# A change to a kernel

A Trainium2 kernel in Tile for eight cores. Each change is traced through the code before it is run; then its result is given, and at the end why.

## The inputs

From the reference program:

~~~python
kernel_name = 'mk_sandwich_d1_jaxref_r4_6669b2'
~~~

The reference program's inputs, by name, type and shape, before any split over the cores:

~~~text
L0_attn_x: bfloat16 [8, 512, 256]
L0_attn_w_q: bfloat16 [256, 1024]
L0_attn_w_kv: bfloat16 [256, 2048]
L0_attn_w_out: bfloat16 [1024, 256]
L0_attn_b_out: bfloat16 [256]
L0_attn_scale: bfloat16 [1, 16, 1, 1]
L0_ffn_w1_w: bfloat16 [1024, 256]
L0_ffn_w1_s: bfloat16 [1024]
L0_ffn_w2_w: bfloat16 [1024, 256]
L0_ffn_w2_s: bfloat16 [1024]
L0_ffn_h1_w: bfloat16 [1024, 1024]
L0_ffn_h1_s: bfloat16 [1024]
L0_ffn_h2_w: bfloat16 [1024, 1024]
L0_ffn_h2_s: bfloat16 [1024]
L0_ffn_w3_w: bfloat16 [256, 1024]
L0_ffn_w3_s: bfloat16 [256]
~~~

## The kernel

This version passes the check below.

~~~python
import concourse.bass as bass
from concourse import mybir
from concourse.masks import make_identity
AF = mybir.ActivationFunctionType
ALU = mybir.AluOpType
BF = mybir.dt.bfloat16
F32 = mybir.dt.float32
SHARD = ("core_a", "core_b", "hbm")
ALL = [list(range(8))]
PSUM = bass.MemoryType.PSUM
def input_shard_spec():
    return {
        "L0_attn_x": (SHARD, None, None),
        "L0_ffn_w1_w": (SHARD, None),
        "L0_ffn_w2_w": (SHARD, None),
        "L0_ffn_h1_w": (SHARD, None),
        "L0_ffn_h2_w": (SHARD, None),
        "L0_ffn_w3_w": (None, SHARD),
    }
def kernel(tc, ins, outs):
    nc = tc.nc
    I = {k.replace("L0_", ""): v[tuple(slice(None) for _ in v.shape)] for k, v in ins.items()}
    out = outs[0]
    from contextlib import ExitStack
    with ExitStack() as ctx:
        cst = ctx.enter_context(tc.tile_pool(name="cst", bufs=1))
        x_sb = cst.tile([128, 4, 256], BF, name="x_sb")
        nc.sync.dma_start(out=x_sb[:], in_=I["attn_x"][0].rearrange("(t p) d -> p t d", p=128))
        wq = cst.tile([128, 2, 1024], BF, name="wq")
        wk = cst.tile([128, 2, 1024], BF, name="wk")
        wv = cst.tile([128, 2, 1024], BF, name="wv")
        wq_d = I["attn_w_q"].rearrange("(k p) n -> p k n", p=128)
        wkv_d = I["attn_w_kv"].rearrange("(k p) n -> p k n", p=128)
        nc.sync.dma_start(out=wq[:, :, 0:512], in_=wq_d[:, :, 0:512])
        nc.sync.dma_start(out=wk[:, :, 0:512], in_=wkv_d[:, :, 0:512])
        raw12 = cst.tile([128, 512], BF, name="raw12")
        rawh1 = cst.tile([128, 1024], BF, name="rawh1")
        rawh2 = cst.tile([128, 1024], BF, name="rawh2")
        raw3 = cst.tile([128, 2, 128], BF, name="raw3")
        nc.scalar.dma_start(out=raw12[:, 0:256], in_=I["ffn_w1_w"])
        nc.scalar.dma_start(out=raw12[:, 256:512], in_=I["ffn_w2_w"])
        nc.scalar.dma_start(out=rawh1[:], in_=I["ffn_h1_w"])
        scl = cst.tile([128, 16], BF, name="scl")
        nc.gpsimd.dma_start(out=scl[:], in_=I["attn_scale"].rearrange("a h b c -> (a b c) h").to_broadcast([128, 16]))
        srow = cst.tile([34, 128], BF, name="srow")
        for n, nm in enumerate(("w1_s", "w2_s", "h1_s", "h2_s")):
            nc.gpsimd.dma_start(out=srow[n * 8:n * 8 + 8, :], in_=I["ffn_" + nm].rearrange("(a p) -> a p", p=128))
        nc.gpsimd.dma_start(out=srow[32:34, :], in_=I["ffn_w3_s"].rearrange("(a p) -> a p", p=128))
        nc.sync.dma_start(out=wv[:, :, 0:512], in_=wkv_d[:, :, 1024:1536])
        nc.sync.dma_start(out=wv[:, :, 512:1024], in_=wkv_d[:, :, 1536:2048])
        nc.sync.dma_start(out=rawh2[:], in_=I["ffn_h2_w"])
        nc.sync.dma_start(out=raw3[:], in_=I["ffn_w3_w"].rearrange("(a p) i -> p a i", p=128))
        nc.sync.dma_start(out=wq[:, :, 512:1024], in_=wq_d[:, :, 512:1024])
        nc.sync.dma_start(out=wk[:, :, 512:1024], in_=wkv_d[:, :, 512:1024])
        wo = cst.tile([128, 8, 256], BF, name="wo")
        nc.sync.dma_start(out=wo[:], in_=I["attn_w_out"].rearrange("(k p) n -> p k n", p=128))
        bo = cst.tile([128, 256], BF, name="bo")
        nc.gpsimd.memset(bo[:], 0.0)
        nc.sync.dma_start(out=bo[0:1, :], in_=I["attn_b_out"].rearrange("(a n) -> a n", a=1))
        ident = cst.tile([128, 128], BF, name="ident")
        make_identity(nc, ident[:])
        sel2 = cst.tile([128, 2], BF, name="sel2")
        nc.vector.memset(sel2[:], 0.0)
        nc.vector.memset(sel2[0:64, 0:1], 1.0)
        nc.vector.memset(sel2[64:128, 1:2], 1.0)
        ones1 = cst.tile([128, 128], BF, name="ones1")
        nc.vector.memset(ones1[:], 1.0)
        selT = cst.tile([128, 4, 128], BF, name="selT")
        for b in range(4):
            nc.vector.tensor_copy(out=selT[:, b, :].rearrange("p (h d) -> p h d", d=64), in_=ident[:, 2 * b:2 * b + 2].unsqueeze(2).to_broadcast([128, 2, 64]))
        rbs = [cst.tile([128, 4, 128], BF, name=f"rb{i}") for i in range(2)]
        for t in rbs:
            nc.gpsimd.memset(t[:], 0.0)
        nhalf = cst.tile([128, 4], F32, name="nhalf")
        nc.vector.memset(nhalf[:], -0.5)
        V = cst.tile([128, 4, 16, 65], BF, name="V")
        nc.vector.memset(V[:, :, :, 64:65], 1.0)
        nc.scalar.preload_act_table_set("natural_log_exp_and_others")
        G1 = cst.tile([128, 8, 512], BF, name="G1")
        G2 = cst.tile([128, 8, 1024], BF, name="G2")
        G3 = cst.tile([128, 8, 1280], BF, name="G3")
        qk = ctx.enter_context(tc.tile_pool(name="qk", bufs=1))
        wrk = ctx.enter_context(tc.tile_pool(name="wrk", bufs=2))
        sml = ctx.enter_context(tc.tile_pool(name="sml", bufs=4))
        def allgather(dst, src):
            with tc.collective(replica_groups=ALL, shared_outs=[dst[:]], sems=1) as cc:
                cc.remote_dma_broadcast_einops(dst[:], src[:], remote_sem=cc.sems[0], repeat="R p f -> S p R f")
                cc.wait_inc(cc.sems[0], 16, acquire=[dst[:]])
        OT = [qk.tile([128, 512], BF, name=f"OT{p}") for p in range(8)]
        with tc.tile_pool(name="ps", bufs=2, space=PSUM) as ps:
            mv = sml.tile([128, 4, 2], F32, name="mv")
            for t in range(4):
                st = sml.tile([128, 6], F32, name="st")
                nc.vector.bn_stats(out=st[:], in_=x_sb[:, t, :])
                nc.vector.bn_aggr(out=mv[:, t, :], in_=st[:])
            rs = sml.tile([128, 4], F32, name="rs")
            nc.vector.tensor_scalar(out=rs[:], in0=mv[:, :, 1], scalar1=1e-5, scalar2=None, op0=ALU.add)
            nc.scalar.activation(rs[:], rs[:], AF.Ln)
            nc.scalar.activation(rs[:], rs[:], AF.Exp, scale=-0.5)
            xn = wrk.tile([128, 4, 256], BF, name="xn", bufs=1)
            xnT = cst.tile([128, 2, 512], BF, name="xnT")
            for t in range(4):
                nc.vector.tensor_scalar(out=xn[:, t, :], in0=x_sb[:, t, :], scalar1=mv[:, t, 0:1], scalar2=rs[:, t:t + 1], op0=ALU.subtract, op1=ALU.mult)
            tp = ps.tile([128, 2, 512], BF, name="tpx", tag="pj")
            for t in range(4):
                for k in range(2):
                    nc.tensor.transpose(tp[:, k, t * 128:(t + 1) * 128], xn[:, t, k * 128:(k + 1) * 128], ident[:])
            nc.vector.tensor_copy(out=xnT[:], in_=tp[:])
            esc = cst.tile([128, 16], F32, name="esc")
            nc.scalar.activation(esc[:], scl[:], AF.Exp)
            nc.vector.tensor_scalar(out=esc[:], in0=esc[:], scalar1=1024.0, scalar2=None, op0=ALU.mult)
            qh, kh = [None] * 8, [None] * 8
            def group(g):
                raws = {}
                sqs = {}
                for a, w in ((0, wq), (1, wk)):
                    for pp in range(2):
                        p = 2 * g + pp
                        pt = ps.tile([128, 512], F32, name="pt", tag="pj")
                        for k in range(2):
                            nc.tensor.matmul(pt[:], lhsT=w[:, k, p * 128:(p + 1) * 128], rhs=xnT[:, k, :], start=(k == 0), stop=(k == 1))
                        raw = wrk.tile([128, 512], BF, name="raw", bufs=8)
                        nc.scalar.copy(raw[:], pt[:])
                        raws[a, pp] = raw
                        sq = wrk.tile([128, 512], BF, name="sq", bufs=4)
                        nc.gpsimd.tensor_tensor(out=sq[:], in0=raw[:], in1=raw[:], op=ALU.mult)
                        sqs[a, pp] = sq
                ss = ps.tile([128, 4, 8], F32, name="ss", tag="pj")
                for a in range(2):
                    for pp in range(2):
                        c = a * 4 + pp * 2
                        for t in range(4):
                            nc.tensor.matmul(ss[:, t, c:c + 2], lhsT=sqs[a, pp][:, t * 128:(t + 1) * 128], rhs=sel2[:], start=True, stop=True)
                sm = sml.tile([128, 4, 8], F32, name="sm")
                nc.vector.tensor_scalar(out=sm[:], in0=ss[:], scalar1=1e-24, scalar2=None, op0=ALU.max)
                nc.scalar.activation(sm[:], sm[:], AF.Ln, scale=float(2 ** 20))
                r = sml.tile([128, 4, 8], F32, name="r")
                nc.scalar.activation(r[:], sm[:], AF.Exp, scale=-0.5)
                rb = rbs[g % 2]
                e4 = esc[:, g * 4:(g + 1) * 4].unsqueeze(1).to_broadcast([128, 4, 4])
                nc.vector.tensor_tensor(out=rb[:, :, 0:4], in0=r[:, :, 0:4], in1=e4, op=ALU.mult)
                nc.vector.tensor_scalar(out=rb[:, :, 4:8], in0=r[:, :, 4:8], scalar1=1024.0, scalar2=None, op0=ALU.mult)
                tr = ps.tile([128, 512], BF, name="tr", tag="pj")
                for t in range(4):
                    nc.tensor.transpose(tr[:, t * 128:(t + 1) * 128], rb[:, t, :], ident[:])
                rT = sml.tile([128, 512], BF, name="rT", bufs=2)
                nc.vector.tensor_copy(out=rT[:], in_=tr[:])
                for pp in range(2):
                    for a, dst in ((0, qh), (1, kh)):
                        bc = ps.tile([128, 512], F32, name="bc", tag="pj")
                        nc.tensor.matmul(bc[:], lhsT=selT[:, a * 2 + pp, :], rhs=rT[:], start=True, stop=True)
                        d = qk.tile([128, 512], BF, name=f"h{a}_{2 * g + pp}")
                        nc.vector.tensor_tensor(out=d[:], in0=bc[:], in1=raws[a, pp][:], op=ALU.mult)
                        dst[2 * g + pp] = d
            def vproj(hh):
                for t in range(4):
                    pt = ps.tile([128, 512], F32, name="pt", tag="pj")
                    for k in range(2):
                        nc.tensor.matmul(pt[:], lhsT=xnT[:, k, t * 128:(t + 1) * 128], rhs=wv[:, k, hh * 512:(hh + 1) * 512], start=(k == 0), stop=(k == 1))
                    nc.vector.tensor_copy(out=V[:, t, hh * 8:(hh + 1) * 8, 0:64], in_=pt[:].rearrange("p (h d) -> p h d", d=64))
            def scores(p):
                PT = wrk.tile([128, 4, 2, 512], BF, name="PT")
                for j in range(4):
                    S = ps.tile([128, 2, 512], F32, name="S", tag="S")
                    for hh in range(2):
                        sl = slice(hh * 64, hh * 64 + 64)
                        nc.tensor.matmul(S[:, hh, :], lhsT=kh[p][sl, j * 128:(j + 1) * 128], rhs=qh[p][sl, :], start=True, stop=True)
                    nc.scalar.activation(PT[:, j, :, :], S[:], AF.Exp)
                return PT
            def av(p, PT):
                osb = wrk.tile([128, 4, 128], BF, name="osb")
                for hh in range(2):
                    O = ps.tile([128, 4, 65], F32, name="O", tag="O")
                    for t in range(4):
                        for j in range(4):
                            nc.tensor.matmul(O[:, t, :], lhsT=PT[:, j, hh, t * 128:(t + 1) * 128], rhs=V[:, j, 2 * p + hh, :], start=(j == 0), stop=(j == 3))
                    ri = sml.tile([128, 4, 1], F32, name="ri")
                    nc.vector.reciprocal(out=ri[:], in_=O[:, :, 64:65])
                    nc.vector.tensor_tensor(out=osb[:, :, hh * 64:hh * 64 + 64], in0=O[:, :, 0:64], in1=ri[:].to_broadcast([128, 4, 64]), op=ALU.mult)
                tp = ps.tile([128, 512], BF, name="tpo", tag="pj")
                for t in range(4):
                    nc.tensor.transpose(tp[:, t * 128:(t + 1) * 128], osb[:, t, :], ident[:])
                nc.vector.tensor_copy(out=OT[p][:], in_=tp[:])
            group(0)
            loc1 = cst.tile([128, 512], BF, name="loc1")
            loc2 = cst.tile([128, 1024], BF, name="loc2")
            loc3 = cst.tile([128, 1280], BF, name="loc3")
            scol = cst.tile([128, 34], F32, name="scol")
            def tblocks(dst, blocks):
                tw = ps.tile([128, 1024], BF, name="tw", tag="pj")
                n = len(blocks)
                for b, src in enumerate(blocks):
                    nc.tensor.transpose(tw[:, b * 128:(b + 1) * 128], src, ident[:])
                nc.vector.tensor_copy(out=dst, in_=tw[:, 0:n * 128])
            tblocks(loc1[:], [raw12[:, b * 128:(b + 1) * 128] for b in range(4)])
            allgather(G1, loc1)
            tblocks(loc2[:], [rawh1[:, b * 128:(b + 1) * 128] for b in range(8)])
            allgather(G2, loc2)
            ts = ps.tile([128, 34], BF, name="ts", tag="pj")
            nc.tensor.transpose(ts[:], srow[:], ident[0:34, 0:34])
            nc.vector.tensor_copy(out=scol[:], in_=ts[:])
            vproj(0)
            PT = scores(0)
            vproj(1)
            for a in range(2):
                nc.vector.tensor_scalar(out=raw3[:, a, :], in0=raw3[:, a, :], scalar1=scol[:, 32 + a:33 + a], scalar2=None, op0=ALU.mult)
            tblocks(loc3[:, 0:1024], [rawh2[:, b * 128:(b + 1) * 128] for b in range(8)])
            tblocks(loc3[:, 1024:1280], [raw3[:, a, :] for a in range(2)])
            allgather(G3, loc3)
            for p in range(8):
                if p < 7 and (p + 1) % 2 == 1:
                    nxt = scores(p + 1)
                    av(p, PT)
                    if p // 2 + 1 < 4:
                        group(p // 2 + 1)
                elif p < 7:
                    nxt = scores(p + 1)
                    av(p, PT)
                else:
                    av(p, PT)
                PT = nxt
        with tc.tile_pool(name="ps2", bufs=2, space=PSUM) as ps:
            x2 = cst.tile([128, 4, 256], F32, name="x2")
            xn2T = cst.tile([128, 2, 512], BF, name="xn2T")
            def ln_stats(src):
                st = sml.tile([128, 6], F32, name="st")
                m = sml.tile([128, 2], F32, name="m")
                nc.vector.bn_stats(out=st[:], in_=src)
                nc.vector.bn_aggr(out=m[:], in_=st[:])
                r = sml.tile([128, 1], F32, name="rst")
                nc.vector.tensor_scalar(out=r[:], in0=m[:, 1:2], scalar1=1e-5, scalar2=None, op0=ALU.add)
                nc.gpsimd.tensor_tensor(out=r[:], in0=r[:], in1=nhalf[:, 0:1], op=ALU.pow)
                return m, r
            def attn_out(t):
                y = ps.tile([128, 256], F32, name="y", tag="y")
                for p in range(8):
                    nc.tensor.matmul(y[:], lhsT=OT[p][:, t * 128:(t + 1) * 128], rhs=wo[:, p, :], start=(p == 0), stop=False)
                nc.tensor.matmul(y[:], lhsT=ones1[:], rhs=bo[:], start=False, stop=True)
                m, r = ln_stats(y[:])
                tmp = wrk.tile([128, 256], F32, name="tmp")
                nc.vector.tensor_scalar(out=tmp[:], in0=y[:], scalar1=m[:, 0:1], scalar2=r[:], op0=ALU.subtract, op1=ALU.mult)
                nc.vector.tensor_tensor(out=x2[:, t, :], in0=tmp[:], in1=x_sb[:, t, :], op=ALU.add)
                m, r = ln_stats(x2[:, t, :])
                xn = wrk.tile([128, 256], BF, name="xn2")
                nc.vector.tensor_scalar(out=xn[:], in0=x2[:, t, :], scalar1=m[:, 0:1], scalar2=r[:], op0=ALU.subtract, op1=ALU.mult)
                tp = ps.tile([128, 2, 128], BF, name="tp2", tag="y")
                for k in range(2):
                    nc.tensor.transpose(tp[:, k, :], xn[:, k * 128:(k + 1) * 128], ident[:])
                nc.scalar.copy(xn2T[:, :, t * 128:(t + 1) * 128], tp[:])
            h = [[[cst.tile([128, 256], BF, name=f"h{l}_{c}_{m}") for m in range(8)] for c in range(2)] for l in range(3)]
            def w12(c):
                cs = slice(c * 256, (c + 1) * 256)
                for m in range(8):
                    z1 = ps.tile([128, 256], F32, name="z1", tag="z")
                    z2 = ps.tile([128, 256], F32, name="z2", tag="z2")
                    for k in range(2):
                        nc.tensor.matmul(z1[:], lhsT=G1[:, m, k * 128:(k + 1) * 128], rhs=xn2T[:, k, cs], start=(k == 0), stop=(k == 1))
                    for k in range(2):
                        nc.tensor.matmul(z2[:], lhsT=G1[:, m, 256 + k * 128:256 + (k + 1) * 128], rhs=xn2T[:, k, cs], start=(k == 0), stop=(k == 1))
                    s = wrk.tile([128, 256], F32, name="s")
                    nc.scalar.activation(s[:], z1[:], AF.Silu, scale=scol[:, m:m + 1])
                    nc.vector.scalar_tensor_tensor(out=h[0][c][m][:], in0=z2[:], scalar=scol[:, 8 + m:9 + m], in1=s[:], op0=ALU.mult, op1=ALU.mult)
            def hid(l, c):
                G = G2 if l == 1 else G3
                for m in range(8):
                    z = ps.tile([128, 256], F32, name="z", tag="z")
                    for k in range(8):
                        nc.tensor.matmul(z[:], lhsT=G[:, m, k * 128:(k + 1) * 128], rhs=h[l - 1][c][k][:], start=(k == 0), stop=(k == 7))
                    col = 8 + l * 8 + m
                    nc.scalar.activation(h[l][c][m][:], z[:], AF.Gelu, scale=scol[:, col:col + 1])
            fin = cst.tile([128, 4, 256], BF, name="fin")
            EV = [cst.tile([128, 8, 512], BF, name=f"EV{c}") for c in range(2)]
            def last(c):
                for tt in range(2):
                    t = 2 * c + tt
                    y = ps.tile([128, 256], F32, name="y3", tag="y")
                    for k in range(8):
                        nc.tensor.matmul(y[:], lhsT=h[2][c][k][:, tt * 128:(tt + 1) * 128], rhs=G3[:, k, 1024:1280], start=(k == 0), stop=(k == 7))
                    m, r = ln_stats(y[:])
                    tmp = wrk.tile([128, 256], F32, name="tmp")
                    nc.vector.tensor_scalar(out=tmp[:], in0=y[:], scalar1=m[:, 0:1], scalar2=r[:], op0=ALU.subtract, op1=ALU.mult)
                    nc.vector.tensor_tensor(out=fin[:, t, :], in0=tmp[:], in1=x2[:, t, :], op=ALU.add)
                src = fin[:, 2 * c:2 * c + 2, :].rearrange("p t d -> p (t d)")
                with tc.collective(replica_groups=ALL, shared_outs=[EV[c][:]], sems=1) as cc:
                    cc.remote_dma_broadcast_einops(EV[c][:], src, remote_sem=cc.sems[0], repeat="R p f -> S p R f")
                    cc.wait_inc(cc.sems[0], 16, acquire=[EV[c][:]])
                for r in range(8):
                    eng = nc.sync if r % 2 == 0 else nc.scalar
                    eng.dma_start(out=out[r, c * 256:(c + 1) * 256, :].rearrange("(t p) d -> p t d", p=128), in_=EV[c][:, r, :].rearrange("p (t d) -> p t d", d=256))
            for t in range(4):
                attn_out(t)
            w12(0)
            w12(1)
            hid(1, 0)
            hid(1, 1)
            hid(2, 0)
            last(0)
            hid(2, 1)
            last(1)
~~~

## The check

Each version is built for the chip and then run in the instruction-level simulator with its race detector on. The run must end, and the outputs must be finite and agree with the reference within bounds. A version can fail by a data race, a semaphore race, a deadlock, NaN or inf, wrong values, a read of memory that it has not written, or a refusal by the build. The simulator fills memory that was never written with NaN and refuses most reads of bytes that still belong to an earlier tile. Tile gives a tile its slot at its first write; tiles of one tag take their slots in the order in which the code first writes them, while other ready work may be reordered; a deadlock over slots is found when the kernel is built.

## Change 1, to the kernel above

~~~diff
--- before.py
+++ after.py
@@ -65,235 +65,296 @@
         nc.vector.memset(sel2[64:128, 1:2], 1.0)
         ones1 = cst.tile([128, 128], BF, name="ones1")
         nc.vector.memset(ones1[:], 1.0)
+        warm = cst.tile([128, 512], BF, name="warm")
+        nc.vector.memset(warm[:], 0.0)
+        nhalf = cst.tile([128, 4], F32, name="nhalf")
+        nc.vector.memset(nhalf[:], -0.5)
         selT = cst.tile([128, 4, 128], BF, name="selT")
         for b in range(4):
             nc.vector.tensor_copy(out=selT[:, b, :].rearrange("p (h d) -> p h d", d=64), in_=ident[:, 2 * b:2 * b + 2].unsqueeze(2).to_broadcast([128, 2, 64]))
         rbs = [cst.tile([128, 4, 128], BF, name=f"rb{i}") for i in range(2)]
         for t in rbs:
             nc.gpsimd.memset(t[:], 0.0)
-        nhalf = cst.tile([128, 4], F32, name="nhalf")
-        nc.vector.memset(nhalf[:], -0.5)
         V = cst.tile([128, 4, 16, 65], BF, name="V")
-        nc.vector.memset(V[:, :, :, 64:65], 1.0)
+        nc.gpsimd.memset(V[:, :, :, 64:65], 1.0)
         nc.scalar.preload_act_table_set("natural_log_exp_and_others")
         G1 = cst.tile([128, 8, 512], BF, name="G1")
         G2 = cst.tile([128, 8, 1024], BF, name="G2")
         G3 = cst.tile([128, 8, 1280], BF, name="G3")
+        loc1 = cst.tile([128, 512], BF, name="loc1")
+        loc2 = cst.tile([128, 1024], BF, name="loc2")
+        loc3 = cst.tile([128, 1280], BF, name="loc3")
+        scol = cst.tile([128, 34], F32, name="scol")
+        hs1 = cst.tile([128, 8], F32, name="hs1")
+        s12 = cst.tile([128, 8], F32, name="s12")
         qk = ctx.enter_context(tc.tile_pool(name="qk", bufs=1))
         wrk = ctx.enter_context(tc.tile_pool(name="wrk", bufs=2))
         sml = ctx.enter_context(tc.tile_pool(name="sml", bufs=4))
+        ps = ctx.enter_context(tc.tile_pool(name="ps", bufs=2, space=PSUM))
+        def pj(shape, dt, name):
+            return ps.tile(shape, dt, name=name, tag="pj", bufs=3)
         def allgather(dst, src):
             with tc.collective(replica_groups=ALL, shared_outs=[dst[:]], sems=1) as cc:
-                cc.remote_dma_broadcast_einops(dst[:], src[:], remote_sem=cc.sems[0], repeat="R p f -> S p R f")
+                cc.remote_dma_broadcast_einops(dst[:], src, remote_sem=cc.sems[0], repeat="R p f -> S p R f")
                 cc.wait_inc(cc.sems[0], 16, acquire=[dst[:]])
-        OT = [qk.tile([128, 512], BF, name=f"OT{p}") for p in range(8)]
-        with tc.tile_pool(name="ps", bufs=2, space=PSUM) as ps:
-            mv = sml.tile([128, 4, 2], F32, name="mv")
-            for t in range(4):
+        OT = [[qk.tile([128, 256], BF, name=f"OT{c}_{p}") for p in range(8)] for c in range(2)]
+        for i in range(6):
+            wps = ps.tile([128, 512], F32, name="wps", tag="O", bufs=1)
+            for _ in range(2):
+                nc.tensor.matmul(wps[:], lhsT=ones1[:], rhs=warm[:], start=True, stop=True)
+        mv = cst.tile([128, 4, 2], F32, name="mv")
+        xn = cst.tile([128, 4, 256], BF, name="xn")
+        xnT = cst.tile([128, 2, 512], BF, name="xnT")
+        for c in range(2):
+            for t in (2 * c, 2 * c + 1):
                 st = sml.tile([128, 6], F32, name="st")
                 nc.vector.bn_stats(out=st[:], in_=x_sb[:, t, :])
                 nc.vector.bn_aggr(out=mv[:, t, :], in_=st[:])
-            rs = sml.tile([128, 4], F32, name="rs")
-            nc.vector.tensor_scalar(out=rs[:], in0=mv[:, :, 1], scalar1=1e-5, scalar2=None, op0=ALU.add)
-            nc.scalar.activation(rs[:], rs[:], AF.Ln)
-            nc.scalar.activation(rs[:], rs[:], AF.Exp, scale=-0.5)
-            xn = wrk.tile([128, 4, 256], BF, name="xn", bufs=1)
-            xnT = cst.tile([128, 2, 512], BF, name="xnT")
+            for t in (2 * c, 2 * c + 1):
+                nc.vector.tensor_scalar(out=xn[:, t, :], in0=x_sb[:, t, :], scalar1=mv[:, t, 0:1], scalar2=None, op0=ALU.subtract)
+            tp = pj([128, 2, 256], BF, "tpx")
+            for t in range(2):
+                for k in range(2):
+                    nc.tensor.transpose(tp[:, k, t * 128:(t + 1) * 128], xn[:, 2 * c + t, k * 128:(k + 1) * 128], ident[:])
+            nc.scalar.copy(xnT[:, :, c * 256:(c + 1) * 256], tp[:])
+        var = cst.tile([128, 4, 1], F32, name="var")
+        nc.vector.tensor_scalar(out=var[:], in0=mv[:, :, 1:2], scalar1=1e-5, scalar2=None, op0=ALU.add)
+        irs2 = cst.tile([128, 4, 1], F32, name="irs2")
+        nc.vector.reciprocal(out=irs2[:], in_=var[:])
+        rs = cst.tile([128, 4, 1], F32, name="rs")
+        nc.scalar.activation(rs[:], var[:], AF.Ln)
+        nc.scalar.activation(rs[:], rs[:], AF.Exp, scale=-0.5)
+        esc = cst.tile([128, 16], F32, name="esc")
+        nc.scalar.activation(esc[:], scl[:], AF.Exp)
+        rsk = cst.tile([128, 4, 1], F32, name="rsk")
+        nc.vector.tensor_scalar(out=rsk[:], in0=rs[:], scalar1=1024.0, scalar2=None, op0=ALU.mult)
+        rse = cst.tile([128, 4, 16], F32, name="rse")
+        nc.vector.tensor_tensor(out=rse[:], in0=rsk[:].to_broadcast([128, 4, 16]), in1=esc[:].unsqueeze(1).to_broadcast([128, 4, 16]), op=ALU.mult)
+        raws, sqs, rTs = {}, {}, {}
+        qh, kh = [None] * 8, [None] * 8
+        def A(g):
+            for pp in range(2):
+                for a, w in ((0, wq), (1, wk)):
+                    p = 2 * g + pp
+                    pt = pj([128, 512], F32, "pt")
+                    for k in range(2):
+                        nc.tensor.matmul(pt[:], lhsT=w[:, k, p * 128:(p + 1) * 128], rhs=xnT[:, k, :], start=(k == 0), stop=(k == 1))
+                    raw = wrk.tile([128, 512], BF, name="raw", bufs=8)
+                    nc.scalar.copy(raw[:], pt[:])
+                    raws[a, p] = raw
+                    sq = wrk.tile([128, 512], BF, name="sq", bufs=8)
+                    nc.vector.tensor_tensor(out=sq[:], in0=raw[:], in1=raw[:], op=ALU.mult)
+                    sqs[a, p] = sq
+        def B(g):
+            ss = pj([128, 4, 8], F32, "ss")
+            for pp in range(2):
+                for a in range(2):
+                    c = a * 4 + pp * 2
+                    for t in range(4):
+                        nc.tensor.matmul(ss[:, t, c:c + 2], lhsT=sqs[a, 2 * g + pp][:, t * 128:(t + 1) * 128], rhs=sel2[:], start=True, stop=True)
+            sm = sml.tile([128, 4, 8], F32, name="sm")
+            nc.vector.tensor_tensor(out=sm[:], in0=ss[:], in1=irs2[:].to_broadcast([128, 4, 8]), op=ALU.mult)
+            nc.vector.tensor_scalar(out=sm[:], in0=sm[:], scalar1=1e-24, scalar2=None, op0=ALU.max)
+            nc.scalar.activation(sm[:], sm[:], AF.Ln, scale=float(2 ** 20))
+            r = sml.tile([128, 4, 8], F32, name="r")
+            nc.scalar.activation(r[:], sm[:], AF.Exp, scale=-0.5)
+            rb = rbs[g % 2]
+            nc.vector.tensor_tensor(out=rb[:, :, 0:4], in0=r[:, :, 0:4], in1=rse[:, :, g * 4:(g + 1) * 4], op=ALU.mult)
+            nc.vector.tensor_tensor(out=rb[:, :, 4:8], in0=r[:, :, 4:8], in1=rsk[:].to_broadcast([128, 4, 4]), op=ALU.mult)
+            tr = pj([128, 512], BF, "tr")
             for t in range(4):
-                nc.vector.tensor_scalar(out=xn[:, t, :], in0=x_sb[:, t, :], scalar1=mv[:, t, 0:1], scalar2=rs[:, t:t + 1], op0=ALU.subtract, op1=ALU.mult)
-            tp = ps.tile([128, 2, 512], BF, name="tpx", tag="pj")
+                nc.tensor.transpose(tr[:, t * 128:(t + 1) * 128], rb[:, t, :], ident[:])
+            rT = wrk.tile([128, 512], BF, name="rT", bufs=2)
+            nc.vector.tensor_copy(out=rT[:], in_=tr[:])
+            rTs[g] = rT
+        def C(g):
+            for pp in range(2):
+                for a, dst in ((0, qh), (1, kh)):
+                    p = 2 * g + pp
+                    bc = pj([128, 512], F32, "bc")
+                    nc.tensor.matmul(bc[:], lhsT=selT[:, a * 2 + pp, :], rhs=rTs[g][:], start=True, stop=True)
+                    d = qk.tile([128, 512], BF, name=f"h{a}_{p}")
+                    nc.vector.tensor_tensor(out=d[:], in0=bc[:], in1=raws[a, p][:], op=ALU.mult)
+                    dst[p] = d
+        def vproj(hh):
             for t in range(4):
-                for k in range(2):
-                    nc.tensor.transpose(tp[:, k, t * 128:(t + 1) * 128], xn[:, t, k * 128:(k + 1) * 128], ident[:])
-            nc.vector.tensor_copy(out=xnT[:], in_=tp[:])
-            esc = cst.tile([128, 16], F32, name="esc")
-            nc.scalar.activation(esc[:], scl[:], AF.Exp)
-            nc.vector.tensor_scalar(out=esc[:], in0=esc[:], scalar1=1024.0, scalar2=None, op0=ALU.mult)
-            qh, kh = [None] * 8, [None] * 8
-            def group(g):
-                raws = {}
-                sqs = {}
-                for a, w in ((0, wq), (1, wk)):
-                    for pp in range(2):
-                        p = 2 * g + pp
-                        pt = ps.tile([128, 512], F32, name="pt", tag="pj")
-                        for k in range(2):
-                            nc.tensor.matmul(pt[:], lhsT=w[:, k, p * 128:(p + 1) * 128], rhs=xnT[:, k, :], start=(k == 0), stop=(k == 1))
-                        raw = wrk.tile([128, 512], BF, name="raw", bufs=8)
-                        nc.scalar.copy(raw[:], pt[:])
-                        raws[a, pp] = raw
-                        sq = wrk.tile([128, 512], BF, name="sq", bufs=4)
-                        nc.gpsimd.tensor_tensor(out=sq[:], in0=raw[:], in1=raw[:], op=ALU.mult)
-                        sqs[a, pp] = sq
-                ss = ps.tile([128, 4, 8], F32, name="ss", tag="pj")
-                for a in range(2):
-                    for pp in range(2):
-                        c = a * 4 + pp * 2
-                        for t in range(4):
-                            nc.tensor.matmul(ss[:, t, c:c + 2], lhsT=sqs[a, pp][:, t * 128:(t + 1) * 128], rhs=sel2[:], start=True, stop=True)
-                sm = sml.tile([128, 4, 8], F32, name="sm")
-                nc.vector.tensor_scalar(out=sm[:], in0=ss[:], scalar1=1e-24, scalar2=None, op0=ALU.max)
-                nc.scalar.activation(sm[:], sm[:], AF.Ln, scale=float(2 ** 20))
-                r = sml.tile([128, 4, 8], F32, name="r")
-                nc.scalar.activation(r[:], sm[:], AF.Exp, scale=-0.5)
-                rb = rbs[g % 2]
-                e4 = esc[:, g * 4:(g + 1) * 4].unsqueeze(1).to_broadcast([128, 4, 4])
-                nc.vector.tensor_tensor(out=rb[:, :, 0:4], in0=r[:, :, 0:4], in1=e4, op=ALU.mult)
-                nc.vector.tensor_scalar(out=rb[:, :, 4:8], in0=r[:, :, 4:8], scalar1=1024.0, scalar2=None, op0=ALU.mult)
-                tr = ps.tile([128, 512], BF, name="tr", tag="pj")
-                for t in range(4):
-                    nc.tensor.transpose(tr[:, t * 128:(t + 1) * 128], rb[:, t, :], ident[:])
-                rT = sml.tile([128, 512], BF, name="rT", bufs=2)
-                nc.vector.tensor_copy(out=rT[:], in_=tr[:])
-                for pp in range(2):
-                    for a, dst in ((0, qh), (1, kh)):
-                        bc = ps.tile([128, 512], F32, name="bc", tag="pj")
-                        nc.tensor.matmul(bc[:], lhsT=selT[:, a * 2 + pp, :], rhs=rT[:], start=True, stop=True)
-                        d = qk.tile([128, 512], BF, name=f"h{a}_{2 * g + pp}")
-                        nc.vector.tensor_tensor(out=d[:], in0=bc[:], in1=raws[a, pp][:], op=ALU.mult)
-                        dst[2 * g + pp] = d
-            def vproj(hh):
-                for t in range(4):
-                    pt = ps.tile([128, 512], F32, name="pt", tag="pj")
-                    for k in range(2):
-                        nc.tensor.matmul(pt[:], lhsT=xnT[:, k, t * 128:(t + 1) * 128], rhs=wv[:, k, hh * 512:(hh + 1) * 512], start=(k == 0), stop=(k == 1))
-                    nc.vector.tensor_copy(out=V[:, t, hh * 8:(hh + 1) * 8, 0:64], in_=pt[:].rearrange("p (h d) -> p h d", d=64))
-            def scores(p):
-                PT = wrk.tile([128, 4, 2, 512], BF, name="PT")
-                for j in range(4):
-                    S = ps.tile([128, 2, 512], F32, name="S", tag="S")
+                pt = pj([128, 512], F32, "pt")
+                for k in range(2):
+                    nc.tensor.matmul(pt[:], lhsT=xnT[:, k, t * 128:(t + 1) * 128], rhs=wv[:, k, hh * 512:(hh + 1) * 512], start=(k == 0), stop=(k == 1))
+                dst = V[:, t, hh * 8:(hh + 1) * 8, 0:64]
+                src = pt[:].rearrange("p (h d) -> p h d", d=64)
+                if t % 2 == 0:
+                    nc.vector.tensor_scalar(out=dst, in0=src, scalar1=rs[:, t, :], scalar2=None, op0=ALU.mult)
+                else:
+                    nc.scalar.mul(dst, src, rs[:, t, :])
+        PTs = {}
+        def S(c, p):
+            PT = wrk.tile([128, 2, 2, 2, 256], BF, name="PT", bufs=3)
+            for jj in range(2):
+                s = ps.tile([128, 2, 2, 256], F32, name="S", tag="S", bufs=2)
+                for j in range(2):
                     for hh in range(2):
                         sl = slice(hh * 64, hh * 64 + 64)
-                        nc.tensor.matmul(S[:, hh, :], lhsT=kh[p][sl, j * 128:(j + 1) * 128], rhs=qh[p][sl, :], start=True, stop=True)
-                    nc.scalar.activation(PT[:, j, :, :], S[:], AF.Exp)
-                return PT
-            def av(p, PT):
-                osb = wrk.tile([128, 4, 128], BF, name="osb")
-                for hh in range(2):
-                    O = ps.tile([128, 4, 65], F32, name="O", tag="O")
-                    for t in range(4):
-                        for j in range(4):
-                            nc.tensor.matmul(O[:, t, :], lhsT=PT[:, j, hh, t * 128:(t + 1) * 128], rhs=V[:, j, 2 * p + hh, :], start=(j == 0), stop=(j == 3))
-                    ri = sml.tile([128, 4, 1], F32, name="ri")
-                    nc.vector.reciprocal(out=ri[:], in_=O[:, :, 64:65])
-                    nc.vector.tensor_tensor(out=osb[:, :, hh * 64:hh * 64 + 64], in0=O[:, :, 0:64], in1=ri[:].to_broadcast([128, 4, 64]), op=ALU.mult)
-                tp = ps.tile([128, 512], BF, name="tpo", tag="pj")
-                for t in range(4):
-                    nc.tensor.transpose(tp[:, t * 128:(t + 1) * 128], osb[:, t, :], ident[:])
-                nc.vector.tensor_copy(out=OT[p][:], in_=tp[:])
-            group(0)
-            loc1 = cst.tile([128, 512], BF, name="loc1")
-            loc2 = cst.tile([128, 1024], BF, name="loc2")
-            loc3 = cst.tile([128, 1280], BF, name="loc3")
-            scol = cst.tile([128, 34], F32, name="scol")
-            def tblocks(dst, blocks):
-                tw = ps.tile([128, 1024], BF, name="tw", tag="pj")
-                n = len(blocks)
-                for b, src in enumerate(blocks):
-                    nc.tensor.transpose(tw[:, b * 128:(b + 1) * 128], src, ident[:])
-                nc.vector.tensor_copy(out=dst, in_=tw[:, 0:n * 128])
-            tblocks(loc1[:], [raw12[:, b * 128:(b + 1) * 128] for b in range(4)])
-            allgather(G1, loc1)
-            tblocks(loc2[:], [rawh1[:, b * 128:(b + 1) * 128] for b in range(8)])
-            allgather(G2, loc2)
-            ts = ps.tile([128, 34], BF, name="ts", tag="pj")
-            nc.tensor.transpose(ts[:], srow[:], ident[0:34, 0:34])
-            nc.vector.tensor_copy(out=scol[:], in_=ts[:])
-            vproj(0)
-            PT = scores(0)
-            vproj(1)
-            for a in range(2):
-                nc.vector.tensor_scalar(out=raw3[:, a, :], in0=raw3[:, a, :], scalar1=scol[:, 32 + a:33 + a], scalar2=None, op0=ALU.mult)
-            tblocks(loc3[:, 0:1024], [rawh2[:, b * 128:(b + 1) * 128] for b in range(8)])
-            tblocks(loc3[:, 1024:1280], [raw3[:, a, :] for a in range(2)])
-            allgather(G3, loc3)
-            for p in range(8):
-                if p < 7 and (p + 1) % 2 == 1:
-                    nxt = scores(p + 1)
-                    av(p, PT)
-                    if p // 2 + 1 < 4:
-                        group(p // 2 + 1)
-                elif p < 7:
-                    nxt = scores(p + 1)
-                    av(p, PT)
-                else:
-                    av(p, PT)
-                PT = nxt
-        with tc.tile_pool(name="ps2", bufs=2, space=PSUM) as ps:
-            x2 = cst.tile([128, 4, 256], F32, name="x2")
-            xn2T = cst.tile([128, 2, 512], BF, name="xn2T")
-            def ln_stats(src):
+                        jt = jj * 2 + j
+                        nc.tensor.matmul(s[:, hh, j, :], lhsT=kh[p][sl, jt * 128:(jt + 1) * 128], rhs=qh[p][sl, c * 256:(c + 1) * 256], start=True, stop=True)
+                nc.scalar.activation(PT[:, jj], s[:], AF.Exp)
+            PTs[c, p] = PT
+        def AV(c, p):
+            PT = PTs.pop((c, p))
+            osb = wrk.tile([128, 2, 128], BF, name="osb")
+            O = ps.tile([128, 2, 2, 65], F32, name="O", tag="O", bufs=1)
+            for hh in range(2):
+                for t in range(2):
+                    for j in range(4):
+                        nc.tensor.matmul(O[:, hh, t, :], lhsT=PT[:, j // 2, hh, j % 2, t * 128:(t + 1) * 128], rhs=V[:, j, 2 * p + hh, :], start=(j == 0), stop=(j == 3))
+            ri = sml.tile([128, 2, 2, 1], F32, name="ri")
+            nc.vector.reciprocal(out=ri[:], in_=O[:, :, :, 64:65])
+            nc.vector.tensor_tensor(out=osb[:].rearrange("p t (h d) -> p h t d", d=64), in0=O[:, :, :, 0:64], in1=ri[:].to_broadcast([128, 2, 2, 64]), op=ALU.mult)
+            tp = pj([128, 256], BF, "tpo")
+            for t in range(2):
+                nc.tensor.transpose(tp[:, t * 128:(t + 1) * 128], osb[:, t, :], ident[:])
+            nc.vector.tensor_copy(out=OT[c][p][:], in_=tp[:])
+        def tblocks(dst, blocks):
+            tw = pj([128, 1024], BF, "tw")
+            n = len(blocks)
+            for b, src in enumerate(blocks):
+                nc.tensor.transpose(tw[:, b * 128:(b + 1) * 128], src, ident[:])
+            nc.vector.tensor_copy(out=dst, in_=tw[:, 0:n * 128])
+        x2 = cst.tile([128, 4, 256], F32, name="x2")
+        xb = cst.tile([128, 4, 256], F32, name="xb")
+        xn2T = cst.tile([128, 2, 512], BF, name="xn2T")
+        def stats2(srcs, n=2):
+            m = sml.tile([128, n, 2], F32, name=f"m{n}")
+            for i in range(n):
                 st = sml.tile([128, 6], F32, name="st")
-                m = sml.tile([128, 2], F32, name="m")
-                nc.vector.bn_stats(out=st[:], in_=src)
-                nc.vector.bn_aggr(out=m[:], in_=st[:])
-                r = sml.tile([128, 1], F32, name="rst")
-                nc.vector.tensor_scalar(out=r[:], in0=m[:, 1:2], scalar1=1e-5, scalar2=None, op0=ALU.add)
-                nc.gpsimd.tensor_tensor(out=r[:], in0=r[:], in1=nhalf[:, 0:1], op=ALU.pow)
-                return m, r
-            def attn_out(t):
-                y = ps.tile([128, 256], F32, name="y", tag="y")
+                nc.vector.bn_stats(out=st[:], in_=srcs[i])
+                nc.vector.bn_aggr(out=m[:, i, :], in_=st[:])
+            r = sml.tile([128, n, 1], F32, name=f"rst{n}")
+            nc.vector.tensor_scalar(out=r[:], in0=m[:, :, 1:2], scalar1=1e-5, scalar2=None, op0=ALU.add)
+            nc.gpsimd.tensor_tensor(out=r[:], in0=r[:], in1=nhalf[:, 0:n].unsqueeze(2), op=ALU.pow)
+            return m, r
+        def OP(c):
+            y = pj([128, 2, 256], F32, "y")
+            for t in range(2):
                 for p in range(8):
-                    nc.tensor.matmul(y[:], lhsT=OT[p][:, t * 128:(t + 1) * 128], rhs=wo[:, p, :], start=(p == 0), stop=False)
-                nc.tensor.matmul(y[:], lhsT=ones1[:], rhs=bo[:], start=False, stop=True)
-                m, r = ln_stats(y[:])
+                    nc.tensor.matmul(y[:, t, :], lhsT=OT[c][p][:, t * 128:(t + 1) * 128], rhs=wo[:, p, :], start=(p == 0), stop=False)
+                nc.tensor.matmul(y[:, t, :], lhsT=ones1[:], rhs=bo[:], start=False, stop=True)
+            m, r = stats2([y[:, 0, :], y[:, 1, :]])
+            for t in range(2):
+                T = 2 * c + t
+                nc.vector.scalar_tensor_tensor(out=x2[:, T, :], in0=y[:, t, :], scalar=r[:, t, :], in1=x_sb[:, T, :], op0=ALU.mult, op1=ALU.add)
+            m2, r2 = stats2([x2[:, 2 * c, :], x2[:, 2 * c + 1, :]])
+            nb = sml.tile([128, 2, 1], F32, name="nb")
+            nc.vector.scalar_tensor_tensor(out=nb[:], in0=m2[:, :, 0:1], scalar=-1.0, in1=r2[:], op0=ALU.mult, op1=ALU.mult)
+            xn2 = wrk.tile([128, 2, 256], BF, name="xn2")
+            nc.scalar.activation(xn2[:, 0, :], x2[:, 2 * c, :], AF.Identity, scale=r2[:, 0, :], bias=nb[:, 0, :])
+            nc.vector.tensor_scalar(out=xn2[:, 1, :], in0=x2[:, 2 * c + 1, :], scalar1=r2[:, 1, :], scalar2=nb[:, 1, :], op0=ALU.mult, op1=ALU.add)
+            tp = pj([128, 2, 256], BF, "tp2")
+            for t in range(2):
+                for k in range(2):
+                    nc.tensor.transpose(tp[:, k, t * 128:(t + 1) * 128], xn2[:, t, k * 128:(k + 1) * 128], ident[:])
+            nc.scalar.copy(xn2T[:, :, c * 256:(c + 1) * 256], tp[:])
+            mr = sml.tile([128, 2, 1], F32, name="mr")
+            nc.vector.tensor_tensor(out=mr[:], in0=m[:, :, 0:1], in1=r[:], op=ALU.mult)
+            for t in range(2):
+                T = 2 * c + t
+                nc.gpsimd.tensor_tensor(out=xb[:, T, :], in0=x2[:, T, :], in1=mr[:, t, :].to_broadcast([128, 256]), op=ALU.subtract)
+        h = [[[cst.tile([128, 256], BF, name=f"h{l}_{c}_{m}") for m in range(8)] for c in range(2)] for l in range(3)]
+        def w12(c):
+            cs = slice(c * 256, (c + 1) * 256)
+            for m in range(8):
+                z = ps.tile([128, 2, 512], F32, name="zz", tag="S", bufs=2)
+                z1, z2 = z[:, 0, 0:256], z[:, 1, 0:256]
+                for k in range(2):
+                    nc.tensor.matmul(z1, lhsT=G1[:, m, k * 128:(k + 1) * 128], rhs=xn2T[:, k, cs], start=(k == 0), stop=(k == 1))
+                for k in range(2):
+                    nc.tensor.matmul(z2, lhsT=G1[:, m, 256 + k * 128:256 + (k + 1) * 128], rhs=xn2T[:, k, cs], start=(k == 0), stop=(k == 1))
+                th = wrk.tile([128, 256], F32, name="th", bufs=3)
+                nc.scalar.activation(th[:], z1, AF.Tanh, scale=hs1[:, m:m + 1])
+                u = wrk.tile([128, 256], F32, name="u", bufs=3)
+                nc.vector.scalar_tensor_tensor(out=u[:], in0=th[:], scalar=1.0, in1=z1, op0=ALU.add, op1=ALU.mult)
+                nc.vector.scalar_tensor_tensor(out=h[0][c][m][:], in0=z2, scalar=s12[:, m:m + 1], in1=u[:], op0=ALU.mult, op1=ALU.mult)
+        def hid(l, c):
+            G = G2 if l == 1 else G3
+            for m in range(8):
+                z = pj([128, 256], F32, "z")
+                for k in range(8):
+                    nc.tensor.matmul(z[:], lhsT=G[:, m, k * 128:(k + 1) * 128], rhs=h[l - 1][c][k][:], start=(k == 0), stop=(k == 7))
+                col = 8 + l * 8 + m
+                nc.scalar.activation(h[l][c][m][:], z[:], AF.Gelu, scale=scol[:, col:col + 1])
+        fin = cst.tile([128, 4, 256], BF, name="fin")
+        def w3(c):
+            for tt in range(2):
+                t = 2 * c + tt
+                y = ps.tile([128, 256], F32, name="y3", tag="S", bufs=2)
+                for k in range(8):
+                    nc.tensor.matmul(y[:], lhsT=h[2][c][k][:, tt * 128:(tt + 1) * 128], rhs=G3[:, k, 1024:1280], start=(k == 0), stop=(k == 7))
+                m, r = stats2([y[:]], 1)
                 tmp = wrk.tile([128, 256], F32, name="tmp")
-                nc.vector.tensor_scalar(out=tmp[:], in0=y[:], scalar1=m[:, 0:1], scalar2=r[:], op0=ALU.subtract, op1=ALU.mult)
-                nc.vector.tensor_tensor(out=x2[:, t, :], in0=tmp[:], in1=x_sb[:, t, :], op=ALU.add)
-                m, r = ln_stats(x2[:, t, :])
-                xn = wrk.tile([128, 256], BF, name="xn2")
-                nc.vector.tensor_scalar(out=xn[:], in0=x2[:, t, :], scalar1=m[:, 0:1], scalar2=r[:], op0=ALU.subtract, op1=ALU.mult)
-                tp = ps.tile([128, 2, 128], BF, name="tp2", tag="y")
-                for k in range(2):
-                    nc.tensor.transpose(tp[:, k, :], xn[:, k * 128:(k + 1) * 128], ident[:])
-                nc.scalar.copy(xn2T[:, :, t * 128:(t + 1) * 128], tp[:])
-            h = [[[cst.tile([128, 256], BF, name=f"h{l}_{c}_{m}") for m in range(8)] for c in range(2)] for l in range(3)]
-            def w12(c):
-                cs = slice(c * 256, (c + 1) * 256)
-                for m in range(8):
-                    z1 = ps.tile([128, 256], F32, name="z1", tag="z")
-                    z2 = ps.tile([128, 256], F32, name="z2", tag="z2")
-                    for k in range(2):
-                        nc.tensor.matmul(z1[:], lhsT=G1[:, m, k * 128:(k + 1) * 128], rhs=xn2T[:, k, cs], start=(k == 0), stop=(k == 1))
-                    for k in range(2):
-                        nc.tensor.matmul(z2[:], lhsT=G1[:, m, 256 + k * 128:256 + (k + 1) * 128], rhs=xn2T[:, k, cs], start=(k == 0), stop=(k == 1))
-                    s = wrk.tile([128, 256], F32, name="s")
-                    nc.scalar.activation(s[:], z1[:], AF.Silu, scale=scol[:, m:m + 1])
-                    nc.vector.scalar_tensor_tensor(out=h[0][c][m][:], in0=z2[:], scalar=scol[:, 8 + m:9 + m], in1=s[:], op0=ALU.mult, op1=ALU.mult)
-            def hid(l, c):
-                G = G2 if l == 1 else G3
-                for m in range(8):
-                    z = ps.tile([128, 256], F32, name="z", tag="z")
-                    for k in range(8):
-                        nc.tensor.matmul(z[:], lhsT=G[:, m, k * 128:(k + 1) * 128], rhs=h[l - 1][c][k][:], start=(k == 0), stop=(k == 7))
-                    col = 8 + l * 8 + m
-                    nc.scalar.activation(h[l][c][m][:], z[:], AF.Gelu, scale=scol[:, col:col + 1])
-            fin = cst.tile([128, 4, 256], BF, name="fin")
-            EV = [cst.tile([128, 8, 512], BF, name=f"EV{c}") for c in range(2)]
-            def last(c):
-                for tt in range(2):
-                    t = 2 * c + tt
-                    y = ps.tile([128, 256], F32, name="y3", tag="y")
-                    for k in range(8):
-                        nc.tensor.matmul(y[:], lhsT=h[2][c][k][:, tt * 128:(tt + 1) * 128], rhs=G3[:, k, 1024:1280], start=(k == 0), stop=(k == 7))
-                    m, r = ln_stats(y[:])
-                    tmp = wrk.tile([128, 256], F32, name="tmp")
-                    nc.vector.tensor_scalar(out=tmp[:], in0=y[:], scalar1=m[:, 0:1], scalar2=r[:], op0=ALU.subtract, op1=ALU.mult)
-                    nc.vector.tensor_tensor(out=fin[:, t, :], in0=tmp[:], in1=x2[:, t, :], op=ALU.add)
-                src = fin[:, 2 * c:2 * c + 2, :].rearrange("p t d -> p (t d)")
-                with tc.collective(replica_groups=ALL, shared_outs=[EV[c][:]], sems=1) as cc:
-                    cc.remote_dma_broadcast_einops(EV[c][:], src, remote_sem=cc.sems[0], repeat="R p f -> S p R f")
-                    cc.wait_inc(cc.sems[0], 16, acquire=[EV[c][:]])
-                for r in range(8):
-                    eng = nc.sync if r % 2 == 0 else nc.scalar
-                    eng.dma_start(out=out[r, c * 256:(c + 1) * 256, :].rearrange("(t p) d -> p t d", p=128), in_=EV[c][:, r, :].rearrange("p (t d) -> p t d", d=256))
-            for t in range(4):
-                attn_out(t)
-            w12(0)
-            w12(1)
-            hid(1, 0)
-            hid(1, 1)
-            hid(2, 0)
-            last(0)
-            hid(2, 1)
-            last(1)
+                nc.vector.tensor_scalar(out=tmp[:], in0=y[:], scalar1=m[:, 0, 0:1], scalar2=None, op0=ALU.subtract)
+                nc.vector.scalar_tensor_tensor(out=fin[:, t, :], in0=tmp[:], scalar=r[:, 0, :], in1=xb[:, t, :], op0=ALU.mult, op1=ALU.add)
+                ev = cst.tile([128, 8, 256], BF, name=f"ev{t}")
+                allgather(ev, fin[:, t, :])
+                nc.sync.dma_start(out=out[:, t * 128:(t + 1) * 128, :].rearrange("r p d -> p r d"), in_=ev[:])
+        A(0)
+        vproj(0)
+        B(0)
+        tblocks(loc1[:], [raw12[:, b * 128:(b + 1) * 128] for b in range(4)])
+        allgather(G1, loc1[:])
+        A(1)
+        C(0)
+        S(0, 0)
+        tblocks(loc2[:], [rawh1[:, b * 128:(b + 1) * 128] for b in range(8)])
+        allgather(G2, loc2[:])
+        B(1)
+        S(0, 1)
+        AV(0, 0)
+        C(1)
+        A(2)
+        S(0, 2)
+        AV(0, 1)
+        ts = pj([128, 34], BF, "ts")
+        nc.tensor.transpose(ts[:], srow[:], ident[0:34, 0:34])
+        nc.vector.tensor_copy(out=scol[:], in_=ts[:])
+        nc.vector.tensor_scalar(out=hs1[:], in0=scol[:, 0:8], scalar1=0.5, scalar2=None, op0=ALU.mult)
+        nc.vector.tensor_tensor(out=s12[:], in0=hs1[:], in1=scol[:, 8:16], op=ALU.mult)
+        for a in range(2):
+            nc.vector.tensor_scalar(out=raw3[:, a, :], in0=raw3[:, a, :], scalar1=scol[:, 32 + a:33 + a], scalar2=None, op0=ALU.mult)
+        B(2)
+        vproj(1)
+        S(0, 3)
+        AV(0, 2)
+        C(2)
+        A(3)
+        S(0, 4)
+        AV(0, 3)
+        B(3)
+        tblocks(loc3[:, 0:1024], [rawh2[:, b * 128:(b + 1) * 128] for b in range(8)])
+        tblocks(loc3[:, 1024:1280], [raw3[:, a, :] for a in range(2)])
+        allgather(G3, loc3[:])
+        S(0, 5)
+        AV(0, 4)
+        C(3)
+        S(0, 6)
+        AV(0, 5)
+        S(0, 7)
+        AV(0, 6)
+        S(1, 0)
+        AV(0, 7)
+        S(1, 1)
+        AV(1, 0)
+        OP(0)
+        for p in range(2, 8):
+            S(1, p)
+            AV(1, p - 1)
+        nc.scalar.preload_act_table_set("gelu_and_others")
+        AV(1, 7)
+        w12(0)
+        OP(1)
+        hid(1, 0)
+        w12(1)
+        hid(2, 0)
+        hid(1, 1)
+        w3(0)
+        hid(2, 1)
+        w3(1)
~~~

### Trace

1. Hunks in order.
- Constants: adds `warm` (1024 B), moves `nhalf`, and moves the `V` ones column to `nc.gpsimd.memset`.
- `loc1`–`loc3` and `scol` move up; `hs1` and `s12` are new.
- PSUM: one pool `ps` with tags `pj` (3), `S` (2) and `O` (1). `ps2` is gone.
- `OT` becomes 16 tiles of [128,256], and warm-up matmuls go into `wps`.
- First LN: `xnT` now holds x minus mean; `irs2`, `rs`, `rsk` and `rse` carry the scale.
- `group` splits into `A`/`B`/`C`, with `sq` at bufs 8. `S`/`AV` work per column half, with `PT` at bufs 3.
- `OP` works on pairs and uses new `xb`; `w12` uses Tanh with `th` and `u` at bufs 3.
- `w3` gathers four `ev` tiles instead of two `EV`.
- The schedule is rewritten.

2. PSUM space. The largest `pj` tiles, `pt` and `bc` [128,512] F32, `y` [128,2,256] F32 and `tw` [128,1024] BF, are 2048 B each: 3 banks. `S` is [128,2,2,256] F32 = 4096 B, 2 banks × 2 = 4. `O` shares its tag with `wps` (2048 B): 1 bank. 3 + 4 + 1 = 8, exactly all the banks.

3. Can two row tiles write one bank in `S`? `s[:, hh, j, :]` puts hh=0 at bytes 0–2047 and hh=1 at 2048–4095. The row tile is chosen by hh too (`sl`), so rows 0–63 always write one bank and rows 64–127 the other. The index `hh` ahead of `j` removes the collision.

4. Accumulation groups sharing a bank: `O[:, hh, t, :]` runs j=0..3 to its end before the next group; `y[:, t, :]` in `OP` runs nine matmuls for t=0, then nine for t=1. The Trainium skill's PSUM page says a first matmul clears bits and not data, so a finished group keeps its sum. In `w12`, z1 and z2 lie in different banks.

5. Attention arithmetic. ss = |raw|², with raw lacking rs. `sm` = ss·`irs2` = |raw·rs|², as before. `rb` multiplies by `rse` = 1024·rs·esc for q and `rsk` = 1024·rs for k, restoring the missing rs per token. V takes `rs[:, t, :]` on the token partition. Equivalent, with the same 1024 cancelling the 2^20 under the root.

6. `OP`: x2 = y·r + x drops mean·r, a constant per token. The second LN subtracts it, and `xb` = x2 − mr restores it for `fin`. `w12`: (tanh(s1·z1/2)+1)·z1·(0.5·s1·s2)·z2 equals silu(s1·z1)·s2·z2. `hs1` and `s12` are written after `ts`, long before `w12(0)`. Values agree.

7. Slots over time. `raw`: A(0) and A(1) fill 8; A(2) comes after C(0) and C(1), A(3) after C(2). `rT` (2): B0, C0, B1, C1, B2, C2, B3, C3. `PT` (3): S(0,0), S(0,1), AV(0,0), S(0,2), AV(0,1), never more than two live. `pj` tiles are consumed within their own stage. Is there a slot cycle? Each holder's reader needs only earlier-written tiles, so none appears.

8. New operands. `u` has `th` in SBUF and z1 in PSUM; `h[0]` has z2 in PSUM and `u` in SBUF: one PSUM tensor each. The new GpSimd subtract reads only `x2` and `mr` in SBUF. `x2` reads y in PSUM and `x_sb` in SBUF. Output: `out[:, t*128:...]` as "p r d" matches `ev` [128, 8, 256], and `ev` is never reused.

9. SBUF space, since several buffers grow. `cst`, bytes per partition:
- `x_sb` 2048, wq/wk/wv 12288, raw12/rawh1/rawh2/raw3 5632, `scl` 32, `srow` 256, `wo` 4096, `bo` 512, `ident` 256, `sel2` 4, `ones1` 256, `warm` 1024, `nhalf` 16, `selT` 1024, `rbs` 2048: 29492.
- `V` 4·16·65·2 = 8320: 37812. G1 8192, G2 16384, G3 20480: 82868. loc1–3 5632: 88500.
- `scol` 136, `hs1` and `s12` 64, `mv` 32, `xn` and `xnT` 4096, four [4,1] tiles 64, `esc` 64, `rse` 256: 93212.
- `x2` and `xb` 8192, `xn2T` 2048, `h` 48·512 = 24576, `fin` 2048, `ev` 4·4096 = 16384: 146460.

10. `qk`: `OT` 16·512 = 8192 and q/k tiles 16·1024 = 16384 bring 171036. `wrk`: `raw` 8192, `sq` 8192, `rT` 2048, `PT` 3·4096 = 12288, `osb` 1024, `xn2` 2048, `th` 3072, `u` 3072, `tmp` 2048 = 41984, giving 213020. `sml`: `st` 96, `sm` 512, `r` 512, `ri` 64, m2 64, rst2 32, `nb` 32, `mr` 32, m1 32, rst1 16 = 1392, giving 214412.

11. The limit: the SBUF page gives 224 KiB less 16 KiB of descriptor scratch, about 208 KiB = 212992. The sum is 1420 B above that, before any padding of small tiles. Do any of these share space? Each `cst` tile has its own name, hence its own tag, and all three SBUF pools stay open to the end, so nothing is handed back.

12. Cross-check on the old version: without `warm`, `xb`, `rse`, `hs1`, `s12` and the small scale tiles, with `xn` in `wrk`, `cst` is near 138.9 kB. `qk` is 24576. `wrk` is `xn` 2048, `raw` 8192, `sq` 4096, `PT` 16384, `osb` 2048, `tmp` 2048, `xn2` 1024, `s` 2048 = 37888. `sml` is about 3.5 kB with `rT`. The total is near 205,000 B, under 212992, which fits with its passing. The growth is chiefly `xb` +4096, `sq` +4096, `th`/`u` +4096 net, `warm` and `xn2` +1024 each, against `PT` −4096 and `osb` −1024.

13. Weighing. Arithmetic, banks, slots and operand rules hold. The one fault is the byte total: about 209.4 KiB against about 208 KiB, which would stop the build on every schedule. The margin is small and the limit is stated as approximate, so some doubt remains. The forecast is a refusal for lack of SBUF.

Verdict before the run: the build refuses it (chance of passing: 33 in 100).

### Result

The version was refused by the build.

~~~text
ValueError: Not enough space for pool "wrk" with 41 kb per partition, max_allocated=0 in MemoryType.SB. There was 40.6875 kb per partition left
Pool allocated at kernel.py:103
~~~

## Trying a fix

Steps 9 to 11 found this fault. The message's 41 kb for `wrk` is step 10's 41984 B; 40.6875 kb left is 41664 B, so `wrk` alone is 320 B short, and `sml` is likely still to be placed. Halving `sq` returns 4096 B, and each `B(g)` precedes `A(g + 1)`.

~~~diff
--- before.py
+++ after.py
@@ -143,5 +143,5 @@
                     nc.scalar.copy(raw[:], pt[:])
                     raws[a, p] = raw
-                    sq = wrk.tile([128, 512], BF, name="sq", bufs=8)
+                    sq = wrk.tile([128, 512], BF, name="sq", bufs=4)
                     nc.vector.tensor_tensor(out=sq[:], in0=raw[:], in1=raw[:], op=ALU.mult)
                     sqs[a, p] = sq
~~~

With four `sq` slots `wrk` needs 37888 B, which leaves 3776 B. `sml` needs 1392 B, or 2048 B if each tile is padded to 32 B, so both pools fit. Each `A` writes four `sq` tiles, and the next `A` comes after the `B` that reads them, so no slot cycle arises. What remains is a second fault that the refusal hid, in the new schedule or the four last gathers; the trace found none. Chance of passing: 83 in 100.

The patched version passed the check.

The run confirms that all pools now fit, and no fault of schedule or gathers showed; how `sml` is padded stays open, and the patched version was not run on a chip. The patch cures the fault for the check. It gives up the four extra `sq` slots, so squares of `A(g + 1)` reuse slots that `B(g)` must first have read. Cutting `PT` to `bufs=2` would also free 4096 B, but was not run.

## Why change 1 failed

The rule is the Trainium skill's SBUF page: 224 KiB per partition less 16 KiB of descriptor scratch, about 208 KiB, shared by all SBUF pools open at once. Before the change `sq` had `bufs=4`, and `xb`, `warm`, `th` and `u` did not exist. The earlier kernel fitted, at about 204812 B unpadded.

On a chip. The build refuses this version, so no program exists and nothing reaches a chip.

The trace in hindsight. The forecast was right. Steps 9 to 11 decided it; their sums for `cst`, `qk`, `wrk` and `sml` hold on a recount, as do step 12's totals for the old kernel. One remark in step 11 is false: it speaks of "all three SBUF pools", but the code opens four, `cst`, `qk`, `wrk` and `sml`. All four stay open to the end, and steps 9 and 10 count all four, so the sum is not affected.

The result settles step 13's doubt about the "approximate" limit. The trace's 212992 − 171036 leaves 41956 B for `wrk`, which is 292 B more than the build found. Padding small `cst` tiles to 32 B would explain 132 of these; the rest is not shown. Step 11 mentioned padding without counting it. The patched version passed, which bears out step 13's finding that arithmetic, banks, slots and operand rules hold.

To carry over. When a change to a nearly full kernel adds or widens tiles or raises `bufs`, add up all SBUF pools open at once in bytes per partition against about 208 KiB, and allow for padding of small tiles when the margin is a few hundred bytes.
